# A change to a kernel

A Trainium2 kernel in raw Bass. Each change is traced through the code before it is run; then its result is given, and at the end why.

## The inputs

From the reference program:

~~~python
kernel_name = 'mk_cond_resid_d1_seqx_r2_0a40cd'
_drawn_inputs = setup_inputs
def setup_inputs(seed: int=0):
    np.random.seed(seed)
    _w = jnp.asarray
    def _rec_inputs():
        import jax
        import jax.numpy as jnp
        _rk = jax.random.key(seed)
        x = -0.000125 + 0.9999 * jax.random.normal(jax.random.fold_in(_rk, 1), (8, 512, 512), jnp.float32)
        _lenS = 512 - jax.random.randint(jax.random.fold_in(_rk, 7), (8,), 0, max(1, 512 // 4) + 1, jnp.int32)
        _lenS2 = 512 - jax.random.randint(jax.random.fold_in(_rk, 8), (8,), 0, max(1, 512 // 4) + 1, jnp.int32)
        cond_1024 = -0.00493535 + 1.00056 * jax.random.normal(jax.random.fold_in(_rk, 11), (8, 512), jnp.float32)
        return (x, cond_1024)
    x, cond_1024 = _rec_inputs()
    def _L0_cond_setup():
        import jax, jax.numpy as jnp
        import numpy as np
        INPUT_DIM = 512
        LATENT_DIM = 512
        key = jax.random.key(seed)
        ks = jax.random.split(key, 8)
        B, T = (64, 256)
        concat_dim = INPUT_DIM + LATENT_DIM
        s = lambda fan_in: 1.0 / np.sqrt(fan_in)
        return {'x': jax.random.normal(ks[0], (B, T, INPUT_DIM), dtype=jnp.float32), 'h0': jax.random.normal(ks[1], (B, LATENT_DIM), dtype=jnp.float32), 'w_W': jax.random.uniform(ks[2], (concat_dim, 2 * LATENT_DIM), jnp.float32, -s(concat_dim), s(concat_dim)), 'w_b': jax.random.uniform(ks[3], (2 * LATENT_DIM,), jnp.float32, -s(concat_dim), s(concat_dim)), 'wx_W': jax.random.uniform(ks[4], (INPUT_DIM, LATENT_DIM), jnp.float32, -s(INPUT_DIM), s(INPUT_DIM)), 'wx_b': jax.random.uniform(ks[5], (LATENT_DIM,), jnp.float32, -s(INPUT_DIM), s(INPUT_DIM)), 'wh_W': jax.random.uniform(ks[6], (LATENT_DIM, LATENT_DIM), jnp.float32, -s(LATENT_DIM), s(LATENT_DIM)), 'wh_b': jax.random.uniform(ks[7], (LATENT_DIM,), jnp.float32, -s(LATENT_DIM), s(LATENT_DIM))}
    _L0_cond_all = _L0_cond_setup()
    _L0_cond_in = {k: v for k, v in _L0_cond_all.items() if k in ('w_W', 'w_b', 'wx_W', 'wx_b', 'wh_W', 'wh_b')}
    del _L0_cond_all
    return {'x': x, 'cond_1024': cond_1024, 'L0_cond_w_W': _L0_cond_in['w_W'], 'L0_cond_w_b': _L0_cond_in['w_b'], 'L0_cond_wx_W': _L0_cond_in['wx_W'], 'L0_cond_wx_b': _L0_cond_in['wx_b'], 'L0_cond_wh_W': _L0_cond_in['wh_W'], 'L0_cond_wh_b': _L0_cond_in['wh_b']}
def setup_inputs(seed=0):
    import zlib
    import numpy as np
    out = dict(_drawn_inputs(seed))
    spreads = {}
    factors = {'L0_cond_w_b': 25.789, 'L0_cond_wx_b': 2.765, 'L0_cond_wh_b': 5.617}
    for name, (base, spread) in spreads.items():
        noise = np.random.default_rng([zlib.crc32(name.encode()), seed]).standard_normal(out[name].shape)
        drawn = base * np.exp(spread * noise) if base else spread * noise
        out[name] = jnp.asarray(drawn.astype(out[name].dtype))
    for name, factor in factors.items():
        out[name] = (out[name] * factor).astype(out[name].dtype)
    return out
~~~

## The kernel

This version passes the check below.

~~~python
import concourse.bass as bass
from concourse import mybir
from contextlib import ExitStack
F32 = mybir.dt.float32
BF16 = mybir.dt.bfloat16
ALU = mybir.AluOpType
ACT = mybir.ActivationFunctionType
AX = mybir.AxisListType
P = 128
Q = 32
def build(nc, x, h0, w_h, w_x, b_x, b_h, out):
    KC, T, B = x.shape[1], x.shape[2], x.shape[3]
    D = KC * P
    GATES = 3
    R, M, Z = range(GATES)
    N = GATES * D
    PARTS = 3
    STEPS = 16
    BLOCKS = T // STEPS
    TOK = STEPS * B
    UNITS = GATES * KC
    Y_HALF = STEPS // 2
    S = STEPS - 1
    TILES = P // Q
    GROUPS = ((R, M, Z),)
    GROUP_OF = {g: (n, group.index(g)) for n, group in enumerate(GROUPS) for g in group}
    x_list = [(u, k) for u in range(UNITS) for k in range(KC)]
    X_PER_STEP = len(x_list) // STEPS
    X_PLAN = [x_list[X_PER_STEP * s:X_PER_STEP * (s + 1)] for s in range(STEPS)]
    X_ENDS = [[u for u, k in plan if k == KC - 1] for plan in X_PLAN]
    PITCH = 2 * B + Q
    ctx = ExitStack()
    with ctx:
        def sb(name, shape, dt):
            return ctx.enter_context(nc.sbuf_tensor(name, shape, dt))
        def sem(name):
            return ctx.enter_context(nc.semaphore(name))
        x_sb = sb("x_sb", [P, KC, T * B], F32)
        wx = sb("wx", [P, KC, UNITS, P], F32)
        wh_rest = sb("wh_rest", [P, KC, N], F32)
        wh = sb("wh", [P, PARTS, KC, TILES, GATES, P], BF16)
        bias_x = sb("bias_x", [P, UNITS], F32)
        bias_h = sb("bias_h", [P, KC], F32)
        xg = sb("xg", [P, 2, STEPS, GATES, KC, B], F32)
        h = sb("h", [P, STEPS, KC, PARTS, B], F32)
        y = sb("y", [P, KC, STEPS, B], F32)
        terms = sb("terms", [P, GATES, KC, PITCH], F32)
        pre_r = sb("pre_r", [P, KC, B], F32)
        pre_z = sb("pre_z", [P, KC, B], F32)
        hm = sb("hm", [P, KC, B], F32)
        r_gate = sb("r_gate", [P, KC, B], F32)
        z_gate = sb("z_gate", [P, KC, B], F32)
        one_minus_z = sb("one_minus_z", [P, KC, B], F32)
        r_hm = sb("r_hm", [P, KC, B], F32)
        m_pre = sb("m_pre", [P, KC, B], F32)
        n_tanh = sb("n_tanh", [P, KC, B], F32)
        zn = sb("zn", [P, KC, B], F32)
        zh = sb("zh", [P, KC, B], F32)
        ps = ctx.enter_context(nc.psum_tensor("ps", [P, 8, 512], F32))
        X_BANK = 6
        h_flat = h[:, :, :, :, :].bitcast(BF16).rearrange("p s c a b -> p s c (a b)")
        def h_top(part, s):
            return h_flat[:, s, :, part * 2 * B + 1:(part + 1) * 2 * B:2]
        wh_flat = wh[:, :, :, :, :, :].rearrange("p a k j g n -> p a k (j g n)")
        def first_term(g):
            return B if g == M else 0
        def transposed(g):
            at = first_term(g) + B
            return terms[:, g, :, at:at + Q]
        def summed(g):
            at = first_term(g)
            return terms[:, g, :, at:at + (1 + PARTS) * B].rearrange("p c (s b) -> p c b s", b=B)
        def product_of(g):
            n, i = GROUP_OF[g]
            return ps[:, n, i * P:(i + 1) * P].rearrange("p (c q) -> p c q", q=Q)
        bias_loaded = sem("bias_loaded")
        h0_loaded = sem("h0_loaded")
        wh_loaded = [sem(f"wh_loaded{k}") for k in range(KC)]
        wx_loaded = sem("wx_loaded")
        x_loaded = sem("x_loaded")
        y_stored = sem("y_stored")
        first_cut = [sem(f"first_cut{k}") for k in range(KC)]
        next_cut = [sem(f"next_cut{k}") for k in range(KC)]
        rest_left = [sem(f"rest_left{k}") for k in range(KC)]
        start_rest = sem("start_rest")
        ps_cleared = sem("ps_cleared")
        group_done = [sem(f"group_done{n}") for n in range(len(GROUPS))]
        x_product = sem("x_product")
        turned = [sem(f"turned{g}") for g in range(GATES)]
        r_summed = sem("r_summed")
        z_summed = sem("z_summed")
        hm_ready = sem("hm_ready")
        r_ready = sem("r_ready")
        z_ready = sem("z_ready")
        r_hm_ready = sem("r_hm_ready")
        m_pre_ready = sem("m_pre_ready")
        tanh_ready = sem("tanh_ready")
        zh_ready = sem("zh_ready")
        zn_ready = sem("zn_ready")
        h_written = sem("h_written")
        rest1_written = sem("rest1_written")
        h_ready = sem("h_ready")
        x_placed = sem("x_placed")
        bh_placed = sem("bh_placed")
        xg_ready = sem("xg_ready")
        y_early = sem("y_early")
        y_late = sem("y_late")
        block = ctx.enter_context(nc.Block())
        def held(eng, value):
            return value if isinstance(value, int) else eng.snap(value)
        @block.sync
        def _(sp):
            sp.sem_inc(y_stored, 16)
            sp.dma_start(h[:, S, :, 0, :], h0).then_inc(h0_loaded, 16)
            sp.dma_start(bias_x[:, :], b_x).then_inc(bias_loaded, 16)
            sp.dma_start(bias_h[:, :], b_h).then_inc(bias_loaded, 16)
            x_flat = x.rearrange("p c t b -> p c (t b)")
            out_flat = out.rearrange("p c t b -> p c (t b)")
            def load_wh(k):
                sp.dma_start(wh_rest[:, k, :], w_h[:, k, :]).then_inc(wh_loaded[k], 16)
            for i in range(2):
                sp.dma_start(x_sb[:, :, i * TOK:(i + 1) * TOK], x_flat[:, :, i * TOK:(i + 1) * TOK])\
                    .then_inc(x_loaded, 16)
            for k in range(KC // 2):
                load_wh(k)
            for k in range(KC):
                sp.dma_start(wx[:, k, :, :], w_x[:, k, :, :]).then_inc(wx_loaded, 16)
            for k in range(KC // 2, KC):
                load_wh(k)
            with sp.Fori(2, BLOCKS) as i:
                sp.wait_ge(x_loaded, sp.snap(i * 16))
                cols = bass.ds(sp.snap(i * TOK), TOK)
                sp.dma_start(x_sb[:, :, cols], x_flat[:, :, cols]).then_inc(x_loaded, 16)
            sp.wait_ge(x_loaded, BLOCKS * 16)
            sp.sem_inc(x_loaded, 16)
            with sp.Fori(0, BLOCKS) as i:
                done = sp.snap(i + 2)
                sp.wait_ge(y_early, done)
                sp.wait_ge(y_late, done)
                sp.dma_start(out_flat[:, :, bass.ds(sp.snap(i * TOK), TOK)],
                             y[:, :, :, :].rearrange("p c t b -> p c (t b)")).then_inc(y_stored, 16)
            sp.wait_ge(y_stored, 16 * (BLOCKS + 1))
        @block.tensor
        def _(pe):
            def x_products(plan, i_next, unit0):
                for u, k in plan:
                    if k == 0 and not (isinstance(unit0, int) and unit0 + u < 2):
                        pe.wait_ge(xg_ready, unit0 + (u - 1))
                    cols = slice(0, TOK) if isinstance(i_next, int) else bass.ds(i_next * TOK, TOK)
                    mm = pe.matmul(ps[:, X_BANK + u % 2, 0:TOK], wx[:, k, u, :], x_sb[:, k, cols],
                                   start=(k == 0), stop=(k == KC - 1))
                    if k == KC - 1:
                        mm.then_inc(x_product, 1)
            def h_products(n, group, s):
                wide = len(group) * P
                for k in range(KC):
                    for part in range(PARTS):
                        for j in range(TILES):
                            at = (j * GATES + group[0]) * P
                            mm = pe.matmul(ps[Q * j:Q * j + PARTS * B, n, 0:wide],
                                           h_flat[:, s - 1 if s else S, k, 1::2],
                                           wh_flat[:, part, k, at:at + wide],
                                           start=(k == 0 and part == 0),
                                           stop=(k == KC - 1 and part == PARTS - 1),
                                           tile_position=(0, Q * j))
                mm.then_inc(group_done[n], 1)
            def step(t0, s):
                nxt = held(pe, t0 + (s + 1))
                pe.wait_ge(h_ready, nxt)
                for n, group in enumerate(GROUPS):
                    h_products(n, group, s)
            pe.wait_ge(x_loaded, 2 * 16)
            pe.wait_ge(wx_loaded, KC * 16)
            x_products(x_list, 0, 0)
            for k in range(KC):
                pe.wait_ge(first_cut[k], 1)
                pe.wait_ge(next_cut[k], PARTS - 1)
            pe.wait_ge(ps_cleared, 1)
            with nc.Fori(0, BLOCKS - 1, engines=(mybir.EngineType.PE,), hint_back_edge=True) as i:
                t0 = pe.snap(i * STEPS)
                nxt_block = pe.snap(i + 1)
                unit0 = pe.snap(i * UNITS + UNITS)
                pe.wait_ge(x_loaded, pe.snap(t0 + 3 * 16))
                for s in range(STEPS):
                    step(t0, s)
                    x_products(X_PLAN[s], nxt_block, unit0)
            for s in range(STEPS):
                step(STEPS * (BLOCKS - 1), s)
        @block.scalar
        def _(act):
            def empty(u, which, unit0):
                g, c = divmod(u, KC)
                act.wait_ge(bias_loaded, 2 * 16)
                act.wait_ge(x_product, unit0 + (u + 1))
                dst = xg[:, which, :, g, c, :].rearrange("p a t b -> p (a t) b")
                act.activation(dst, ps[:, X_BANK + u % 2, 0:TOK].rearrange("p (t b) -> p t b", b=B),
                               ACT.Identity, bias=bias_x[:, u:u + 1]).then_inc(xg_ready, 1)
            def step(t0, s, other, unit0, last):
                nxt = held(act, t0 + (s + 1))
                act.wait_ge(r_summed, nxt)
                act.activation(r_gate[:, :, :], pre_r[:, :, :], ACT.Sigmoid).then_inc(r_ready, 1)
                act.wait_ge(z_summed, nxt)
                act.activation(one_minus_z[:, :, :], pre_z[:, :, :], ACT.Sigmoid, scale=-1.0)
                act.activation(z_gate[:, :, :], pre_z[:, :, :], ACT.Sigmoid).then_inc(z_ready, 1)
                act.wait_ge(m_pre_ready, nxt)
                act.activation(n_tanh[:, :, :], m_pre[:, :, :], ACT.Tanh).then_inc(tanh_ready, 1)
                if not last:
                    for u in X_ENDS[s]:
                        empty(u, other, unit0)
            act.wait_ge(bias_loaded, 2 * 16)
            act.activation(n_tanh[:, :, 0], bias_h[:, :], ACT.Sigmoid)
            bh = bias_h[:, :].unsqueeze(2).to_broadcast([P, KC, B])
            act.activation(terms[:, M, :, B:2 * B], bh, ACT.Copy).then_inc(bh_placed, 1)
            def cut_part(part, k):
                act.wait_ge(rest_left[k], part)
                act.activation(wh[:, part, k].rearrange("p j g n -> p (j g n)"), wh_rest[:, k, :], ACT.Copy)\
                    .then_inc(next_cut[k], 1)
            for part, k in ((1, 0), (1, 1), (2, 0), (2, 1)):
                cut_part(part, k)
            cuts = {5: [(1, 2)], 8: [(1, 3), (2, 2)], 10: [(2, 3)]}
            for u in range(UNITS):
                empty(u, slice(0, 1), 0)
                for part, k in cuts.get(u, []):
                    cut_part(part, k)
            with nc.Fori(0, BLOCKS - 1, engines=(mybir.EngineType.Activation,), hint_back_edge=True) as i:
                t0 = act.snap(i * STEPS)
                other = bass.ds(act.snap((i + 1) % 2), 1)
                unit0 = act.snap(i * UNITS + UNITS)
                for s in range(STEPS):
                    step(t0, s, other, unit0, False)
            for s in range(STEPS):
                step(STEPS * (BLOCKS - 1), s, None, None, True)
        @block.vector
        def _(dve):
            def turn(g, nxt):
                dve.wait_ge(group_done[GROUP_OF[g][0]], nxt)
                dve.transpose(transposed(g), product_of(g)).then_inc(turned[g], 1)
            def sum_up(g, dst, done, nxt):
                dve.wait_ge(turned[g], nxt)
                dve.tensor_reduce(dst[:, :, :], summed(g), AX.X, ALU.add).then_inc(done, 1)
            def step(t0, i, s):
                nxt = held(dve, t0 + (s + 1))
                if s == 0:
                    dve.wait_ge(y_early, held(dve, i + 1))
                if s == Y_HALF:
                    dve.wait_ge(y_late, held(dve, i + 1))
                dve.wait_ge(x_placed, nxt)
                turn(R, nxt)
                sum_up(R, pre_r, r_summed, nxt)
                turn(M, nxt)
                sum_up(M, hm, hm_ready, nxt)
                turn(Z, nxt)
                dve.wait_ge(r_ready, nxt)
                dve.wait_ge(hm_ready, nxt)
                dve.tensor_tensor(r_hm[:, :, :], r_gate[:, :, :], hm[:, :, :], ALU.mult).then_inc(r_hm_ready, 1)
                sum_up(Z, pre_z, z_summed, nxt)
                dve.wait_ge(r_hm_ready, nxt)
                dve.tensor_tensor(m_pre[:, :, :], r_hm[:, :, :], terms[:, M, :, 0:B], ALU.add)\
                    .then_inc(m_pre_ready, 1)
                dve.wait_ge(tanh_ready, nxt)
                dve.tensor_tensor(zn[:, :, :], one_minus_z[:, :, :], n_tanh[:, :, :], ALU.mult).then_inc(zn_ready, 1)
                dve.wait_ge(zh_ready, nxt)
                dve.wait_ge(zn_ready, nxt)
                dve.tensor_tensor(h[:, s, :, 0, :], zn[:, :, :], zh[:, :, :], ALU.add).then_inc(h_written, 1)
                dve.wait_ge(h_written, nxt)
                dve.tensor_tensor(h[:, s, :, 1, :], h[:, s, :, 0, :], h_top(0, s), ALU.subtract)\
                    .then_inc(rest1_written, 1)
                dve.wait_ge(rest1_written, nxt)
                dve.tensor_tensor(h[:, s, :, 2, :], h[:, s, :, 1, :], h_top(1, s), ALU.subtract).then_inc(h_ready, 1)
            dve.memset(ps[:, 0:len(GROUPS), :], 0.0).then_inc(ps_cleared, 1)
            dve.wait_ge(h0_loaded, 16)
            dve.tensor_tensor(h[:, S, :, 1, :], h[:, S, :, 0, :], h_top(0, S), ALU.subtract).then_inc(start_rest, 1)
            dve.wait_ge(start_rest, 1)
            dve.tensor_tensor(h[:, S, :, 2, :], h[:, S, :, 1, :], h_top(1, S), ALU.subtract).then_inc(h_ready, 1)
            def take_off(part, k):
                dve.tensor_tensor(wh_rest[:, k, :], wh_rest[:, k, :], wh[:, part, k].rearrange("p j g n -> p (j g n)"),
                                  ALU.subtract).then_inc(rest_left[k], 1)
            for k in range(KC):
                dve.wait_ge(wh_loaded[k], 16)
                dve.tensor_copy(wh[:, 0, k].rearrange("p j g n -> p (j g n)"), wh_rest[:, k, :]).then_inc(first_cut[k], 1)
                dve.wait_ge(first_cut[k], 1)
                take_off(0, k)
                if k % 2:
                    for k1 in (k - 1, k):
                        dve.wait_ge(next_cut[k1], 1)
                        take_off(1, k1)
            dve.wait_ge(bh_placed, 1)
            with nc.Fori(0, BLOCKS - 1, engines=(mybir.EngineType.DVE,), hint_back_edge=True) as i:
                t0 = dve.snap(i * STEPS)
                for s in range(STEPS):
                    step(t0, i, s)
            for s in range(STEPS):
                step(STEPS * (BLOCKS - 1), BLOCKS - 1, s)
        @block.gpsimd
        def _(pool):
            def place_x(which, s):
                pool.tensor_copy(terms[:, :, :, 0:B],
                                 xg[:, which, s].rearrange("p a g c b -> p (a g) c b")).then_inc(x_placed, 1)
            def add_x(s0, base, early_or_late):
                cols = base + s0 * B
                xs = x_sb[:, :, cols:cols + Y_HALF * B] if isinstance(cols, int) else \
                    x_sb[:, :, bass.ds(cols, Y_HALF * B)]
                pool.tensor_tensor(y[:, :, s0:s0 + Y_HALF, :], xs.rearrange("p c (t b) -> p c t b", b=B),
                                   h[:, s0:s0 + Y_HALF, :, 0, :].rearrange("p t c b -> p c t b"), ALU.add)\
                    .then_inc(early_or_late, 1)
            def step(t0, s, this, other, unit0, last):
                nxt = held(pool, t0 + (s + 1))
                pool.wait_ge(z_ready, nxt)
                pool.tensor_tensor(zh[:, :, :], z_gate[:, :, :], h[:, s - 1 if s else S, :, 0, :], ALU.mult)\
                    .then_inc(zh_ready, 1)
                if s < S:
                    pool.wait_ge(m_pre_ready, nxt)
                    place_x(this, s + 1)
                elif not last:
                    pool.wait_ge(xg_ready, unit0 + UNITS)
                    pool.wait_ge(m_pre_ready, nxt)
                    place_x(other, 0)
                if s % Y_HALF == Y_HALF - 1:
                    if s == Y_HALF - 1:
                        pool.wait_ge(y_stored, held(pool, t0 + 16))
                    pool.wait_ge(x_loaded, 16)
                    pool.wait_ge(h_written, nxt)
                    add_x(s + 1 - Y_HALF, t0 * B, y_early if s < Y_HALF else y_late)
            pool.sem_inc(y_early, 1)
            pool.sem_inc(y_late, 1)
            pool.wait_ge(xg_ready, UNITS)
            place_x(slice(0, 1), 0)
            with nc.Fori(0, BLOCKS - 1, engines=(mybir.EngineType.Pool,), hint_back_edge=True) as i:
                t0 = pool.snap(i * STEPS)
                this = bass.ds(pool.snap(i % 2), 1)
                other = bass.ds(pool.snap((i + 1) % 2), 1)
                unit0 = pool.snap(i * UNITS + UNITS)
                for s in range(STEPS):
                    step(t0, s, this, other, unit0, False)
            final = slice((BLOCKS - 1) % 2, (BLOCKS - 1) % 2 + 1)
            for s in range(STEPS):
                step(STEPS * (BLOCKS - 1), s, final, None, None, True)
def kernel(x, cond_1024, L0_cond_w_W, L0_cond_w_b, L0_cond_wx_W, L0_cond_wx_b, L0_cond_wh_W, L0_cond_wh_b):
    import numpy as np
    import concourse.bacc as bacc
    from concourse.bass_utils import run_bass_kernel_spmd
    x, cond = np.asarray(x), np.asarray(cond_1024)
    w_W, wx_W, wh_W = np.asarray(L0_cond_w_W), np.asarray(L0_cond_wx_W), np.asarray(L0_cond_wh_W)
    w_b, wx_b, wh_b = np.asarray(L0_cond_w_b), np.asarray(L0_cond_wx_b), np.asarray(L0_cond_wh_b)
    B, T, D = x.shape
    KC = D // P
    J = P // Q
    def by_partition(a, axis):
        a = np.moveaxis(a, axis, 0)
        a = a.reshape(J, KC, Q, *a.shape[1:]).swapaxes(1, 2)
        return a.reshape(P, KC, *a.shape[3:])
    def gates(rz, m):
        return [rz[..., 0:D], m, rz[..., D:2 * D]]
    rows_h = by_partition(np.stack(gates(w_W[D:], wh_W), 1), 0)
    rows_x = by_partition(np.stack(gates(w_W[:D], wx_W), 1), 0)
    arrays = {
        "x": np.ascontiguousarray(by_partition(x, 2).transpose(0, 1, 3, 2)),
        "h0": np.ascontiguousarray(by_partition(cond, 1)),
        "w_h": np.ascontiguousarray(rows_h.reshape(P, KC, 3, J, P).transpose(0, 1, 3, 2, 4).reshape(P, KC, 3 * D)),
        "w_x": np.ascontiguousarray(rows_x.reshape(P, KC, 3, J, KC, Q).transpose(0, 1, 2, 4, 3, 5)
                                    .reshape(P, KC, 3 * KC, P)),
        "b_x": np.ascontiguousarray(by_partition(np.stack(gates(w_b, wx_b), 1), 0).transpose(0, 2, 1)
                                    .reshape(P, 3 * KC)),
        "b_h": np.ascontiguousarray(by_partition(wh_b, 0)),
    }
    nc = bacc.Bacc("TRN2", target_bir_lowering=False, num_devices=1)
    args = {n: nc.dram_tensor(f"in_{n}", a.shape, F32, kind="ExternalInput").ap() for n, a in arrays.items()}
    out = nc.dram_tensor("out_h", (P, KC, T, B), F32, kind="ExternalOutput").ap()
    build(nc, out=out, **args)
    r = run_bass_kernel_spmd(nc, [{f"in_{n}": a for n, a in arrays.items()}], core_ids=[0])
    got = r.results[0]["out_h"]
    got = got.reshape(J, Q, KC, T, B).transpose(4, 3, 0, 2, 1)
    return np.ascontiguousarray(got.reshape(B, T, D))
~~~

## The check

Each version is built for the chip and then run in the instruction-level simulator with its race detector on. The run must end, and the outputs must be finite and agree with the reference within bounds. A version can fail by a data race, a semaphore race, a deadlock, NaN or inf, wrong values, a read of memory that it has not written, or a refusal by the build. The simulator fills memory that was never written with NaN and refuses most reads of bytes that still belong to an earlier tile. The race detector takes semaphore waits and drains, with what follows from them, as order. Queue order serves between TensorE's matmuls and transposes, except in the row-tile case below; on another engine it does not order a compute instruction's write after an earlier compute instruction's read, whatever the distance. It also counts as data races, when nothing orders them, two engines on one PSUM bank and 32-partition quadrant, reads included; two matmuls from different row tiles of one tiling mode into one bank and quadrant; and two Pool instructions in which different Q7 cores both read or both write the same 16 partitions, the cores being counted from each operand's start partition. A wait on an engine's compute instruction covers its earlier compute instructions. Most reads of SBUF or PSUM bytes last written under another tensor's name are refused, padding included.

## Change 1, to the kernel above

~~~diff
--- before.py
+++ after.py
@@ -15,6 +15,9 @@
     R, M, Z = range(GATES)
     N = GATES * D
     PARTS = 3
+    HALVES = 2
+    HC = KC // HALVES
+    HB = HC * B
     STEPS = 16
     BLOCKS = T // STEPS
     TOK = STEPS * B
@@ -22,57 +25,61 @@
     Y_HALF = STEPS // 2
     S = STEPS - 1
     TILES = P // Q
-    GROUPS = ((R, M, Z),)
-    GROUP_OF = {g: (n, group.index(g)) for n, group in enumerate(GROUPS) for g in group}
+    RM = 2 * P
     x_list = [(u, k) for u in range(UNITS) for k in range(KC)]
     X_PER_STEP = len(x_list) // STEPS
     X_PLAN = [x_list[X_PER_STEP * s:X_PER_STEP * (s + 1)] for s in range(STEPS)]
     X_ENDS = [[u for u, k in plan if k == KC - 1] for plan in X_PLAN]
-    PITCH = 2 * B + Q
+    PITCH = B + Q
+    SLOTS = PARTS + 1
+    TRI = 3
+    REGION = HB * TRI
+    HALF = PARTS * REGION + 2
     ctx = ExitStack()
     with ctx:
         def sb(name, shape, dt):
             return ctx.enter_context(nc.sbuf_tensor(name, shape, dt))
         def sem(name):
             return ctx.enter_context(nc.semaphore(name))
+        def halves(name):
+            return [sem(f"{name}{o}") for o in range(HALVES)]
         x_sb = sb("x_sb", [P, KC, T * B], F32)
         wx = sb("wx", [P, KC, UNITS, P], F32)
         wh_rest = sb("wh_rest", [P, KC, N], F32)
-        wh = sb("wh", [P, PARTS, KC, TILES, GATES, P], BF16)
+        wh = sb("wh", [P, PARTS, KC, N], BF16)
         bias_x = sb("bias_x", [P, UNITS], F32)
         bias_h = sb("bias_h", [P, KC], F32)
         xg = sb("xg", [P, 2, STEPS, GATES, KC, B], F32)
-        h = sb("h", [P, STEPS, KC, PARTS, B], F32)
+        h_0 = sb("h_0", [P, KC, B], F32)
+        h = sb("h", [P, STEPS, HALVES, HALF], F32)
         y = sb("y", [P, KC, STEPS, B], F32)
-        terms = sb("terms", [P, GATES, KC, PITCH], F32)
         pre_r = sb("pre_r", [P, KC, B], F32)
-        pre_z = sb("pre_z", [P, KC, B], F32)
-        hm = sb("hm", [P, KC, B], F32)
-        r_gate = sb("r_gate", [P, KC, B], F32)
-        z_gate = sb("z_gate", [P, KC, B], F32)
-        one_minus_z = sb("one_minus_z", [P, KC, B], F32)
-        r_hm = sb("r_hm", [P, KC, B], F32)
-        m_pre = sb("m_pre", [P, KC, B], F32)
-        n_tanh = sb("n_tanh", [P, KC, B], F32)
-        zn = sb("zn", [P, KC, B], F32)
-        zh = sb("zh", [P, KC, B], F32)
+        pre_z = sb("pre_z", [P, HALVES, HC, B], F32)
+        m_by = sb("m_by", [P, HALVES, HB, 2], F32)
+        m_add = sb("m_add", [P, HALVES, HB, 2], F32)
+        m_pre = sb("m_pre", [P, HALVES, HB, 2], F32)
+        h_by = sb("h_by", [P, HALVES, HB, TRI], F32)
+        warm = sb("warm", [P, KC], F32)
         ps = ctx.enter_context(nc.psum_tensor("ps", [P, 8, 512], F32))
-        X_BANK = 6
-        h_flat = h[:, :, :, :, :].bitcast(BF16).rearrange("p s c a b -> p s c (a b)")
-        def h_top(part, s):
-            return h_flat[:, s, :, part * 2 * B + 1:(part + 1) * 2 * B:2]
-        wh_flat = wh[:, :, :, :, :, :].rearrange("p a k j g n -> p a k (j g n)")
-        def first_term(g):
-            return B if g == M else 0
-        def transposed(g):
-            at = first_term(g) + B
-            return terms[:, g, :, at:at + Q]
-        def summed(g):
-            at = first_term(g)
-            return terms[:, g, :, at:at + (1 + PARTS) * B].rearrange("p c (s b) -> p c b s", b=B)
-        def product_of(g):
-            n, i = GROUP_OF[g]
-            return ps[:, n, i * P:(i + 1) * P].rearrange("p (c q) -> p c q", q=Q)
+        RM_BANK, R_TERMS, M_TERMS, Z_BANK, X_BANK = 0, 1, 2, 3, 5
+        def terms(g):
+            return ps[:, R_TERMS + g, 0:KC * PITCH].rearrange("p (c w) -> p c w", w=PITCH)
+        def mid(part, s, o):
+            at = 1 + part * REGION
+            return h[:, s, o, at:at + REGION].rearrange("p (i w) -> p i w", w=TRI)[:, :, 1]
+        h_bf = h[:, :, :, :].bitcast(BF16)
+        def mid_top(part, s, o):
+            at = 2 * (1 + part * REGION)
+            return h_bf[:, s, o, at:at + 2 * REGION].rearrange("p (i w) -> p i w", w=2 * TRI)[:, :, 3]
+        def parts_of(s, k):
+            o, ci = divmod(k, HC)
+            at = 2 * (1 + TRI * ci + 1) + 1
+            step = 2 * TRI * HC
+            return h_bf[:, s, o, at:at + step * (PARTS * B - 1) + 1:step]
+        def by_chunk(a, slot):
+            return a[:, :, :, slot].rearrange("p o (b c) -> p o c b", c=HC)
+        def z_slots(o):
+            return ps[:, Z_BANK + o, 0:HC * SLOTS * B].rearrange("p (c s b) -> p c s b", c=HC, s=SLOTS)
         bias_loaded = sem("bias_loaded")
         h0_loaded = sem("h0_loaded")
         wh_loaded = [sem(f"wh_loaded{k}") for k in range(KC)]
@@ -82,27 +89,30 @@
         first_cut = [sem(f"first_cut{k}") for k in range(KC)]
         next_cut = [sem(f"next_cut{k}") for k in range(KC)]
         rest_left = [sem(f"rest_left{k}") for k in range(KC)]
-        start_rest = sem("start_rest")
+        start_h = sem("start_h")
         ps_cleared = sem("ps_cleared")
-        group_done = [sem(f"group_done{n}") for n in range(len(GROUPS))]
+        constants = sem("constants")
+        rm_done = sem("rm_done")
+        z_done = halves("z_done")
         x_product = sem("x_product")
-        turned = [sem(f"turned{g}") for g in range(GATES)]
+        r_turned = sem("r_turned")
+        m_turned = sem("m_turned")
         r_summed = sem("r_summed")
-        z_summed = sem("z_summed")
-        hm_ready = sem("hm_ready")
+        hm_summed = sem("hm_summed")
+        z_summed = halves("z_summed")
         r_ready = sem("r_ready")
-        z_ready = sem("z_ready")
-        r_hm_ready = sem("r_hm_ready")
-        m_pre_ready = sem("m_pre_ready")
-        tanh_ready = sem("tanh_ready")
-        zh_ready = sem("zh_ready")
-        zn_ready = sem("zn_ready")
-        h_written = sem("h_written")
-        rest1_written = sem("rest1_written")
-        h_ready = sem("h_ready")
-        x_placed = sem("x_placed")
+        z_ready = halves("z_ready")
+        m_pre_ready = halves("m_pre_ready")
+        tanh_ready = halves("tanh_ready")
+        h_written = halves("h_written")
+        rest1_written = halves("rest1_written")
+        h_ready = halves("h_ready")
+        xr_placed = sem("xr_placed")
+        xz_placed = sem("xz_placed")
+        xm_placed = sem("xm_placed")
         bh_placed = sem("bh_placed")
         xg_ready = sem("xg_ready")
+        xg_turned = sem("xg_turned")
         y_early = sem("y_early")
         y_late = sem("y_late")
         block = ctx.enter_context(nc.Block())
@@ -111,7 +121,7 @@
         @block.sync
         def _(sp):
             sp.sem_inc(y_stored, 16)
-            sp.dma_start(h[:, S, :, 0, :], h0).then_inc(h0_loaded, 16)
+            sp.dma_start(h_0[:, :, :], h0).then_inc(h0_loaded, 16)
             sp.dma_start(bias_x[:, :], b_x).then_inc(bias_loaded, 16)
             sp.dma_start(bias_h[:, :], b_h).then_inc(bias_loaded, 16)
             x_flat = x.rearrange("p c t b -> p c (t b)")
@@ -151,24 +161,38 @@
                                    start=(k == 0), stop=(k == KC - 1))
                     if k == KC - 1:
                         mm.then_inc(x_product, 1)
-            def h_products(n, group, s):
-                wide = len(group) * P
-                for k in range(KC):
+            def rm_products(ks, s):
+                for k in ks:
                     for part in range(PARTS):
                         for j in range(TILES):
-                            at = (j * GATES + group[0]) * P
-                            mm = pe.matmul(ps[Q * j:Q * j + PARTS * B, n, 0:wide],
-                                           h_flat[:, s - 1 if s else S, k, 1::2],
-                                           wh_flat[:, part, k, at:at + wide],
+                            mm = pe.matmul(ps[Q * j:Q * j + PARTS * B, RM_BANK, 0:RM],
+                                           parts_of(s - 1 if s else S, k),
+                                           wh[:, part, k, j * RM:(j + 1) * RM],
                                            start=(k == 0 and part == 0),
                                            stop=(k == KC - 1 and part == PARTS - 1),
                                            tile_position=(0, Q * j))
-                mm.then_inc(group_done[n], 1)
+                return mm
+            def z_products(o, s):
+                for ci in range(HC):
+                    col = 2 * D + (HC * o + ci) * P
+                    for k in range(KC):
+                        for part in range(PARTS):
+                            mm = pe.matmul(ps[:, Z_BANK + o, ci * SLOTS * B:(ci * SLOTS + PARTS) * B],
+                                           wh[:, part, k, col:col + P], parts_of(s - 1 if s else S, k),
+                                           start=(ci == 0 and k == 0 and part == 0),
+                                           stop=(ci == HC - 1 and k == KC - 1 and part == PARTS - 1),
+                                           skip_group_check=True)
+                return mm
             def step(t0, s):
                 nxt = held(pe, t0 + (s + 1))
-                pe.wait_ge(h_ready, nxt)
-                for n, group in enumerate(GROUPS):
-                    h_products(n, group, s)
+                pe.wait_ge(m_turned, nxt)
+                pe.wait_ge(h_ready[0], nxt)
+                rm_products(range(HC), s)
+                pe.wait_ge(h_ready[1], nxt)
+                rm_products(range(HC, KC), s).then_inc(rm_done, 1)
+                pe.wait_ge(xz_placed, nxt)
+                for o in range(HALVES):
+                    z_products(o, s).then_inc(z_done[o], 1)
             pe.wait_ge(x_loaded, 2 * 16)
             pe.wait_ge(wx_loaded, KC * 16)
             x_products(x_list, 0, 0)
@@ -195,26 +219,51 @@
                 dst = xg[:, which, :, g, c, :].rearrange("p a t b -> p (a t) b")
                 act.activation(dst, ps[:, X_BANK + u % 2, 0:TOK].rearrange("p (t b) -> p t b", b=B),
                                ACT.Identity, bias=bias_x[:, u:u + 1]).then_inc(xg_ready, 1)
-            def step(t0, s, other, unit0, last):
+            def place_xr(which, s):
+                act.activation(terms(R)[:, :, 0:B], xg[:, which, s, R].rearrange("p a c b -> p (a c) b"), ACT.Copy)\
+                    .then_inc(xr_placed, 1)
+            def place_xz(which, s):
+                dst = ps[:, Z_BANK:Z_BANK + HALVES, 0:HC * SLOTS * B] \
+                    .rearrange("p o (c s b) -> p o c s b", c=HC, s=SLOTS)[:, :, :, PARTS, :]
+                src = xg[:, which, s, Z].rearrange("p a (o c) b -> p (a o) c b", c=HC)
+                act.activation(dst, src, ACT.Copy).then_inc(xz_placed, 1)
+            def update(o, nxt):
+                act.wait_ge(z_summed[o], nxt)
+                act.activation(h_by[:, o, :, 2].rearrange("p (b c) -> p c b", c=HC), pre_z[:, o, :, :], ACT.Sigmoid)\
+                    .then_inc(z_ready[o], 1)
+            def new(o, s, nxt):
+                act.wait_ge(m_pre_ready[o], nxt)
+                n_twice = h[:, s - 1 if s else S, o, 1:1 + REGION].rearrange("p (i w) -> p i w", w=TRI)[:, :, 0::2]
+                act.activation(n_twice, m_pre[:, o, :, 1].unsqueeze(2).to_broadcast([P, HB, 2]), ACT.Tanh)\
+                    .then_inc(tanh_ready[o], 1)
+            def step(t0, s, this, other, unit0, last):
                 nxt = held(act, t0 + (s + 1))
                 act.wait_ge(r_summed, nxt)
-                act.activation(r_gate[:, :, :], pre_r[:, :, :], ACT.Sigmoid).then_inc(r_ready, 1)
-                act.wait_ge(z_summed, nxt)
-                act.activation(one_minus_z[:, :, :], pre_z[:, :, :], ACT.Sigmoid, scale=-1.0)
-                act.activation(z_gate[:, :, :], pre_z[:, :, :], ACT.Sigmoid).then_inc(z_ready, 1)
-                act.wait_ge(m_pre_ready, nxt)
-                act.activation(n_tanh[:, :, :], m_pre[:, :, :], ACT.Tanh).then_inc(tanh_ready, 1)
+                act.activation(by_chunk(m_by, 1), pre_r[:, :, :].rearrange("p (o c) b -> p o c b", c=HC), ACT.Sigmoid)\
+                    .then_inc(r_ready, 1)
+                update(0, nxt)
+                new(0, s, nxt)
+                update(1, nxt)
+                new(1, s, nxt)
                 if not last:
                     for u in X_ENDS[s]:
                         empty(u, other, unit0)
+                if s < S:
+                    place_xr(this, s + 1)
+                    place_xz(this, s + 1)
+                elif not last:
+                    act.wait_ge(xg_ready, unit0 + UNITS)
+                    act.sem_inc(xg_turned, 1)
+                    place_xr(other, 0)
+                    place_xz(other, 0)
             act.wait_ge(bias_loaded, 2 * 16)
-            act.activation(n_tanh[:, :, 0], bias_h[:, :], ACT.Sigmoid)
+            act.activation(warm[:, :], bias_h[:, :], ACT.Sigmoid)
+            act.wait_ge(ps_cleared, 1)
             bh = bias_h[:, :].unsqueeze(2).to_broadcast([P, KC, B])
-            act.activation(terms[:, M, :, B:2 * B], bh, ACT.Copy).then_inc(bh_placed, 1)
+            act.activation(terms(M)[:, :, 0:B], bh, ACT.Copy).then_inc(bh_placed, 1)
             def cut_part(part, k):
                 act.wait_ge(rest_left[k], part)
-                act.activation(wh[:, part, k].rearrange("p j g n -> p (j g n)"), wh_rest[:, k, :], ACT.Copy)\
-                    .then_inc(next_cut[k], 1)
+                act.activation(wh[:, part, k, :], wh_rest[:, k, :], ACT.Copy).then_inc(next_cut[k], 1)
             for part, k in ((1, 0), (1, 1), (2, 0), (2, 1)):
                 cut_part(part, k)
             cuts = {5: [(1, 2)], 8: [(1, 3), (2, 2)], 10: [(2, 3)]}
@@ -222,62 +271,101 @@
                 empty(u, slice(0, 1), 0)
                 for part, k in cuts.get(u, []):
                     cut_part(part, k)
+            act.wait_ge(xg_ready, UNITS)
+            place_xr(slice(0, 1), 0)
+            place_xz(slice(0, 1), 0)
             with nc.Fori(0, BLOCKS - 1, engines=(mybir.EngineType.Activation,), hint_back_edge=True) as i:
                 t0 = act.snap(i * STEPS)
+                this = bass.ds(act.snap(i % 2), 1)
                 other = bass.ds(act.snap((i + 1) % 2), 1)
                 unit0 = act.snap(i * UNITS + UNITS)
                 for s in range(STEPS):
-                    step(t0, s, other, unit0, False)
+                    step(t0, s, this, other, unit0, False)
+            final = slice((BLOCKS - 1) % 2, (BLOCKS - 1) % 2 + 1)
             for s in range(STEPS):
-                step(STEPS * (BLOCKS - 1), s, None, None, True)
+                step(STEPS * (BLOCKS - 1), s, final, None, None, True)
         @block.vector
         def _(dve):
-            def turn(g, nxt):
-                dve.wait_ge(group_done[GROUP_OF[g][0]], nxt)
-                dve.transpose(transposed(g), product_of(g)).then_inc(turned[g], 1)
-            def sum_up(g, dst, done, nxt):
-                dve.wait_ge(turned[g], nxt)
-                dve.tensor_reduce(dst[:, :, :], summed(g), AX.X, ALU.add).then_inc(done, 1)
+            def turn(g, done):
+                dve.transpose(terms(g)[:, :, B:B + Q],
+                              ps[:, RM_BANK, g * P:(g + 1) * P].rearrange("p (c q) -> p c q", q=Q)).then_inc(done, 1)
+            def summed(g):
+                return terms(g)[:, :, 0:(1 + PARTS) * B].rearrange("p c (s b) -> p c b s", b=B)
+            def sum_z(o, nxt):
+                dve.wait_ge(z_done[o], nxt)
+                dve.tensor_reduce(pre_z[:, o, :, :], z_slots(o).rearrange("p c s b -> p c b s"), AX.X, ALU.add)\
+                    .then_inc(z_summed[o], 1)
+            def mix_m(o):
+                dve.tensor_tensor_scan(m_pre[:, o].rearrange("p i w -> p (i w)"),
+                                       m_by[:, o].rearrange("p i w -> p (i w)"),
+                                       m_add[:, o].rearrange("p i w -> p (i w)"), 0.0, ALU.mult, ALU.add)\
+                    .then_inc(m_pre_ready[o], 1)
+            def mix_h(o, s, nxt):
+                dve.wait_ge(z_ready[o], nxt)
+                dve.wait_ge(tanh_ready[o], nxt)
+                dve.tensor_tensor_scan(h[:, s, o, 0:REGION], h_by[:, o].rearrange("p i w -> p (i w)"),
+                                       h[:, s - 1 if s else S, o, 1:1 + REGION], 0.0, ALU.mult, ALU.add)\
+                    .then_inc(h_written[o], 1)
+            def write_rest1(o, s, nxt):
+                dve.wait_ge(h_written[o], nxt)
+                dve.tensor_tensor(mid(1, s, o), mid(0, s, o), mid_top(0, s, o), ALU.subtract)\
+                    .then_inc(rest1_written[o], 1)
+            def write_rest2(o, s, nxt):
+                dve.wait_ge(rest1_written[o], nxt)
+                dve.tensor_tensor(mid(2, s, o), mid(1, s, o), mid_top(1, s, o), ALU.subtract).then_inc(h_ready[o], 1)
             def step(t0, i, s):
                 nxt = held(dve, t0 + (s + 1))
                 if s == 0:
                     dve.wait_ge(y_early, held(dve, i + 1))
                 if s == Y_HALF:
                     dve.wait_ge(y_late, held(dve, i + 1))
-                dve.wait_ge(x_placed, nxt)
-                turn(R, nxt)
-                sum_up(R, pre_r, r_summed, nxt)
-                turn(M, nxt)
-                sum_up(M, hm, hm_ready, nxt)
-                turn(Z, nxt)
+                dve.wait_ge(rm_done, nxt)
+                turn(R, r_turned)
+                turn(M, m_turned)
+                dve.wait_ge(xr_placed, nxt)
+                dve.wait_ge(r_turned, nxt)
+                dve.tensor_reduce(pre_r[:, :, :], summed(R), AX.X, ALU.add).then_inc(r_summed, 1)
+                dve.wait_ge(m_turned, held(dve, t0 + (s + 2)))
+                dve.tensor_reduce(by_chunk(m_add, 0), summed(M).rearrange("p (o c) b s -> p o c b s", c=HC),
+                                  AX.X, ALU.add).then_inc(hm_summed, 1)
+                sum_z(0, nxt)
+                dve.wait_ge(xm_placed, nxt)
+                dve.wait_ge(hm_summed, nxt)
                 dve.wait_ge(r_ready, nxt)
-                dve.wait_ge(hm_ready, nxt)
-                dve.tensor_tensor(r_hm[:, :, :], r_gate[:, :, :], hm[:, :, :], ALU.mult).then_inc(r_hm_ready, 1)
-                sum_up(Z, pre_z, z_summed, nxt)
-                dve.wait_ge(r_hm_ready, nxt)
-                dve.tensor_tensor(m_pre[:, :, :], r_hm[:, :, :], terms[:, M, :, 0:B], ALU.add)\
-                    .then_inc(m_pre_ready, 1)
-                dve.wait_ge(tanh_ready, nxt)
-                dve.tensor_tensor(zn[:, :, :], one_minus_z[:, :, :], n_tanh[:, :, :], ALU.mult).then_inc(zn_ready, 1)
-                dve.wait_ge(zh_ready, nxt)
-                dve.wait_ge(zn_ready, nxt)
-                dve.tensor_tensor(h[:, s, :, 0, :], zn[:, :, :], zh[:, :, :], ALU.add).then_inc(h_written, 1)
-                dve.wait_ge(h_written, nxt)
-                dve.tensor_tensor(h[:, s, :, 1, :], h[:, s, :, 0, :], h_top(0, s), ALU.subtract)\
-                    .then_inc(rest1_written, 1)
-                dve.wait_ge(rest1_written, nxt)
-                dve.tensor_tensor(h[:, s, :, 2, :], h[:, s, :, 1, :], h_top(1, s), ALU.subtract).then_inc(h_ready, 1)
-            dve.memset(ps[:, 0:len(GROUPS), :], 0.0).then_inc(ps_cleared, 1)
+                mix_m(0)
+                sum_z(1, nxt)
+                mix_m(1)
+                mix_h(0, s, nxt)
+                write_rest1(0, s, nxt)
+                write_rest2(0, s, nxt)
+                mix_h(1, s, nxt)
+                write_rest1(1, s, nxt)
+                write_rest2(1, s, nxt)
+            dve.memset(ps[:, RM_BANK:M_TERMS + 1, :], 0.0).then_inc(ps_cleared, 1)
+            dve.memset(h[:, :, :, :], 0.0).then_inc(start_h, 1)
+            dve.memset(m_by[:, :, :, :], 0.0).then_inc(constants, 1)
+            dve.memset(h_by[:, :, :, :], 0.0).then_inc(constants, 1)
+            dve.wait_ge(constants, 2)
+            dve.memset(h_by[:, :, :, 1], -1.0).then_inc(constants, 1)
+            dve.wait_ge(constants, 3)
+            dve.sem_inc(m_turned, 1)
             dve.wait_ge(h0_loaded, 16)
-            dve.tensor_tensor(h[:, S, :, 1, :], h[:, S, :, 0, :], h_top(0, S), ALU.subtract).then_inc(start_rest, 1)
-            dve.wait_ge(start_rest, 1)
-            dve.tensor_tensor(h[:, S, :, 2, :], h[:, S, :, 1, :], h_top(1, S), ALU.subtract).then_inc(h_ready, 1)
+            dve.wait_ge(start_h, 1)
+            for o in range(HALVES):
+                dve.tensor_copy(mid(0, S, o).rearrange("p (b c) -> p c b", c=HC),
+                                h_0[:, HC * o:HC * (o + 1), :]).then_inc(start_h, 1)
+            dve.wait_ge(start_h, 3)
+            for o in range(HALVES):
+                dve.tensor_tensor(mid(1, S, o), mid(0, S, o), mid_top(0, S, o), ALU.subtract).then_inc(start_h, 1)
+            dve.wait_ge(start_h, 5)
+            for o in range(HALVES):
+                dve.tensor_tensor(mid(2, S, o), mid(1, S, o), mid_top(1, S, o), ALU.subtract).then_inc(h_ready[o], 1)
             def take_off(part, k):
-                dve.tensor_tensor(wh_rest[:, k, :], wh_rest[:, k, :], wh[:, part, k].rearrange("p j g n -> p (j g n)"),
-                                  ALU.subtract).then_inc(rest_left[k], 1)
+                dve.tensor_tensor(wh_rest[:, k, :], wh_rest[:, k, :], wh[:, part, k, :], ALU.subtract)\
+                    .then_inc(rest_left[k], 1)
             for k in range(KC):
                 dve.wait_ge(wh_loaded[k], 16)
-                dve.tensor_copy(wh[:, 0, k].rearrange("p j g n -> p (j g n)"), wh_rest[:, k, :]).then_inc(first_cut[k], 1)
+                dve.tensor_copy(wh[:, 0, k, :], wh_rest[:, k, :]).then_inc(first_cut[k], 1)
                 dve.wait_ge(first_cut[k], 1)
                 take_off(0, k)
                 if k % 2:
@@ -293,38 +381,41 @@
                 step(STEPS * (BLOCKS - 1), BLOCKS - 1, s)
         @block.gpsimd
         def _(pool):
-            def place_x(which, s):
-                pool.tensor_copy(terms[:, :, :, 0:B],
-                                 xg[:, which, s].rearrange("p a g c b -> p (a g) c b")).then_inc(x_placed, 1)
+            def place_xm(which, s):
+                for o in range(HALVES):
+                    placed = pool.tensor_copy(m_add[:, o, :, 1].rearrange("p (b c) -> p c b", c=HC),
+                                              xg[:, which, s, M, HC * o:HC * (o + 1), :]
+                                              .rearrange("p a c b -> p (a c) b"))
+                placed.then_inc(xm_placed, 1)
             def add_x(s0, base, early_or_late):
                 cols = base + s0 * B
-                xs = x_sb[:, :, cols:cols + Y_HALF * B] if isinstance(cols, int) else \
-                    x_sb[:, :, bass.ds(cols, Y_HALF * B)]
-                pool.tensor_tensor(y[:, :, s0:s0 + Y_HALF, :], xs.rearrange("p c (t b) -> p c t b", b=B),
-                                   h[:, s0:s0 + Y_HALF, :, 0, :].rearrange("p t c b -> p c t b"), ALU.add)\
-                    .then_inc(early_or_late, 1)
+                for c in range(KC):
+                    o, ci = divmod(c, HC)
+                    xs = x_sb[:, c, cols:cols + Y_HALF * B] if isinstance(cols, int) else \
+                        x_sb[:, c, bass.ds(cols, Y_HALF * B)]
+                    at = 1 + TRI * ci + 1
+                    hs = h[:, s0:s0 + Y_HALF, o, at:at + TRI * HC * (B - 1) + 1:TRI * HC]
+                    last = pool.tensor_tensor(y[:, c, s0:s0 + Y_HALF, :], xs.rearrange("p (t b) -> p t b", b=B), hs, ALU.add)
+                last.then_inc(early_or_late, 1)
             def step(t0, s, this, other, unit0, last):
                 nxt = held(pool, t0 + (s + 1))
-                pool.wait_ge(z_ready, nxt)
-                pool.tensor_tensor(zh[:, :, :], z_gate[:, :, :], h[:, s - 1 if s else S, :, 0, :], ALU.mult)\
-                    .then_inc(zh_ready, 1)
-                if s < S:
-                    pool.wait_ge(m_pre_ready, nxt)
-                    place_x(this, s + 1)
-                elif not last:
+                if s == S and not last:
                     pool.wait_ge(xg_ready, unit0 + UNITS)
-                    pool.wait_ge(m_pre_ready, nxt)
-                    place_x(other, 0)
+                if s < S or not last:
+                    pool.wait_ge(m_pre_ready[0], nxt)
+                    pool.wait_ge(m_pre_ready[1], nxt)
+                    place_xm(this if s < S else other, (s + 1) % STEPS)
                 if s % Y_HALF == Y_HALF - 1:
                     if s == Y_HALF - 1:
                         pool.wait_ge(y_stored, held(pool, t0 + 16))
                     pool.wait_ge(x_loaded, 16)
-                    pool.wait_ge(h_written, nxt)
+                    pool.wait_ge(h_written[0], nxt)
+                    pool.wait_ge(h_written[1], nxt)
                     add_x(s + 1 - Y_HALF, t0 * B, y_early if s < Y_HALF else y_late)
             pool.sem_inc(y_early, 1)
             pool.sem_inc(y_late, 1)
             pool.wait_ge(xg_ready, UNITS)
-            place_x(slice(0, 1), 0)
+            place_xm(slice(0, 1), 0)
             with nc.Fori(0, BLOCKS - 1, engines=(mybir.EngineType.Pool,), hint_back_edge=True) as i:
                 t0 = pool.snap(i * STEPS)
                 this = bass.ds(pool.snap(i % 2), 1)
@@ -353,10 +444,12 @@
         return [rz[..., 0:D], m, rz[..., D:2 * D]]
     rows_h = by_partition(np.stack(gates(w_W[D:], wh_W), 1), 0)
     rows_x = by_partition(np.stack(gates(w_W[:D], wx_W), 1), 0)
+    rm_cols = rows_h[:, :, 0:2].reshape(P, KC, 2, J, P).swapaxes(2, 3).reshape(P, KC, 2 * D)
+    z_cols = rows_h[:, :, 2].reshape(P, KC, J, KC, Q).swapaxes(2, 3).reshape(P, KC, D)
     arrays = {
         "x": np.ascontiguousarray(by_partition(x, 2).transpose(0, 1, 3, 2)),
         "h0": np.ascontiguousarray(by_partition(cond, 1)),
-        "w_h": np.ascontiguousarray(rows_h.reshape(P, KC, 3, J, P).transpose(0, 1, 3, 2, 4).reshape(P, KC, 3 * D)),
+        "w_h": np.ascontiguousarray(np.concatenate([rm_cols, z_cols], 2)),
         "w_x": np.ascontiguousarray(rows_x.reshape(P, KC, 3, J, KC, Q).transpose(0, 1, 2, 4, 3, 5)
                                     .reshape(P, KC, 3 * KC, P)),
         "b_x": np.ascontiguousarray(by_partition(np.stack(gates(w_b, wx_b), 1), 0).transpose(0, 2, 1)
~~~

### Trace

1. The diff, hunk by hunk.
 - Constants: HC=2, HB=16, PITCH=40, SLOTS=4, TRI=3, REGION=48, HALF=146; GROUPS goes.
 - Buffers: `h` becomes [P,16,2,146], and `m_pre` [P,2,16,2]; new `h_0`, `m_by`, `m_add`, `h_by`, `warm`; `terms` moves from SBUF to PSUM banks 1 (R) and 2 (M); RM products use bank 0, Z banks 3 and 4, x products 5 and 6.
 - Semaphores: many split per half; `x_placed` becomes `xr_placed`, `xz_placed`, `xm_placed`; new `rm_done`, `z_done`, `constants`, `xg_turned`.
 - PE: `rm_products` in column tiles; `z_products` with stationary weights.
 - ACT: places x for R and Z in PSUM, writes r, z and tanh into scan operands.
 - DVE: two scans replace the elementwise chain; start-up memsets.
 - Pool: `place_xm`, and `add_x` per chunk. Host: `w_h` column order.

2. Host order against products. `rm_cols` is (j, gate, 128), and `rm_products` takes `j * RM:(j + 1) * RM`, so tile j yields R at 0:128 and M at 128:256, as `turn` reads. `z_cols` is (c, j, q), and `col = 2 * D + (HC * o + ci) * P` makes output partition 32j+q. Both match the layout of `by_partition`.

3. Scan algebra. For m: element 0 has multiplier 0 and adds hm; element 1 gives r*hm + x. For h: 0 and n give n; -1 and h give h-n; z and n give z(h-n)+n, the same value as (1-z)n+zh. The output goes to 0:48, element 3i+2, and `mid(0)` is 1+3i+1 = 3i+2. The last i=15 gives 47; tanh writes indices 1+3i and 3+3i, ending at 48, inside 146. Part 2 reaches 97+48=145. `parts_of` steps 12 bf16 elements, and 8*12=96 is one region; its largest index for ci=1 is 11+276=287 of 292. The indices agree.

4. First reads. Could NaN enter from the spare places of `h` or `m_by`? `memset(h...)`, `memset(m_by...)` and `memset(h_by...)` cover them, with `constants` waited at 2 before the -1 column. RM rows 24–31 of each quadrant come from the memset of banks 0–2, and PE waits on `ps_cleared`. Nothing unwritten is read here.

5. Z accumulation. `start` is set only at ci=0, k=0, part=0. The Trainium skill's PSUM page states that such a matmul clears bits over the bank and leaves data, so the x value in slot 3 survives, and ci=1 overwrites on clear bits, then adds. Columns are 0:24 and 32:56, with x at 24:32 and 56:64. The sum is right.

6. Z bank sharing. Can ACT's `place_xz` for step s+1 meet DVE's `sum_z`? ACT has waited in `new(1, s, nxt)` on `m_pre_ready[1]`, which DVE raises after both `sum_z`. PE then has `pe.wait_ge(xz_placed, nxt)` before `z_products`. These waits order banks 3 and 4.

7. RM bank. PE waits `m_turned >= s+1` before overwriting bank 0; DVE's `sem_inc(m_turned, 1)` gives 1 for step 0, and each M turn adds one. Since R turns before M on DVE, waiting on M covers it. Bank 0 is ordered, and the increments are too: the turn that makes 2 needs `rm_done`, which needs m_turned at 1.

8. Bank 1, R terms. ACT writes it by `activation(terms(R)[:, :, 0:B], ...)`, columns 0:8 of each 40. DVE writes it by `dve.transpose(terms(g)[:, :, B:B + Q], ...)`, columns 8:40. Both cover all 128 partitions. The bytes differ, but the bank and quadrants are the same; the skill's PSUM page states that two engines on one bank and quadrant collide at any address. What orders them at step 0? DVE runs:
 `dve.wait_ge(rm_done, nxt)`
 `turn(R, r_turned)`
 `turn(M, m_turned)`
 `dve.wait_ge(xr_placed, nxt)`.
 The wait for ACT stands after the transpose. Does `rm_done` = 1 carry it? PE passes `x_products`, whose last wait is `xg_ready >= 10` for u=11; then `first_cut`, `next_cut` and `ps_cleared`; then `m_turned` and `h_ready`. ACT's last `next_cut` follows u=10. After that ACT still has `empty(11)`, its wait on `xg_ready` at 12, and `place_xr`. PE's `xz_placed` wait comes only after `rm_done`. So no path leads from `place_xr` at step 0 to the first R transpose.
 In the other direction, ACT's `place_xr` there waits on nothing that DVE raises after the transpose. The pair is unordered.

9. A middle step, s=5. PE starts RM after `h_ready[1]`=6, from step 4's `mix_h(1)`, which needed `tanh_ready[1]`=5. ACT issues `place_xr(this, 5)` after that tanh. DVE's turn after `rm_done`=6 still has no wait on `xr_placed`=6. With step 5's R reduction ACT is later ordered, but not the transpose. The pair recurs each step, the block edge included: at s=15 ACT additionally waits `xg_ready` before placing, and the last block repeats step 5's shape.

10. Bank 2, M terms, by contrast: ACT's `bh_placed` write happens once, and DVE has `dve.wait_ge(bh_placed, 1)` before its loop. ACT in turn waited `ps_cleared` before writing. That one closes.

11. Other accesses. Pool overwrites `m_add` slot 1 after both `m_pre_ready`; ACT overwrites `m_by` after `new(1)`'s wait; DVE rewrites `m_pre` after `tanh_ready`; `h_by` is rewritten after a later DVE `z_summed`. `h[s]` is rewritten after `y_early`/`y_late`, and Pool's reads of the middle elements do not overlap ACT's tanh bytes. These are ordered.

12. Legality and waiting. Each DVE instruction reads at most one PSUM tensor, Pool touches none, and PSUM writes are fp32. The first round resolves: PE needs m_turned=1 and h_ready=1, both given at start; ACT needs `r_summed`, which needs `xr_placed`=1, given before the loop. No cycle appears.

13. Weighing. The arithmetic, layouts and counts hold, and no hang shows. The unordered pair in step 8 exists on every schedule at the first recurrent step: ACT's `place_xr` and DVE's R transpose in bank 1, with the `xr_placed` wait placed one stage too late. The forecast is a data race report of the PSUM bank kind.

Verdict before the run: it fails with a data race (chance of passing: 5 in 100).

### Result

The version failed with a data race.

~~~text
PsumBankConflict: PSUM bank conflict (core 0): DVE WRITE(ps) and the earlier Activation WRITE(ps) both use PSUM bank 1, partitions 0-31, and nothing orders them: the earlier instruction is Activation instruction #23 and engine DVE is only synchronized with Activation instructions through #21.
Prior Instruction I-3589 : ACT Activation wait:S[xg_ready]>=12 out=[dt.float32@ps_set+512:[[4096, 128], [40, 4], [1, 8]]] in=[dt.float32@xg_set:[[3072, 128], [1, 32]], 0, 1, 0] func=ActivationFunctionType.Copy  update:S[xr_placed]++1
Current Instruction I-4398 : DVE StreamTranspose wait:S[rm_done]>=R[DVE_tmp_4395] out=[dt.float32@ps_set+520:[[4096, 128], [40, 4], [1, 32]]] in=[dt.float32@ps_set:[[4096, 128], [1, 128]]]  update:S[r_turned]++1
~~~

## Trying a fix

Step 8 found this: Activation #23, `xr_placed`++, is step 0's `place_xr` at ps+512; the DVE StreamTranspose at ps+520 is `turn(R, r_turned)`, waiting only on `rm_done`. DVE knows Activation through #21. The `xr_placed` wait must precede that transpose, at every step.

~~~diff
--- before.py
+++ after.py
@@ -321,7 +321,7 @@
                     dve.wait_ge(y_late, held(dve, i + 1))
                 dve.wait_ge(rm_done, nxt)
+                dve.wait_ge(xr_placed, nxt)
                 turn(R, r_turned)
                 turn(M, m_turned)
-                dve.wait_ge(xr_placed, nxt)
                 dve.wait_ge(r_turned, nxt)
                 dve.tensor_reduce(pre_r[:, :, :], summed(R), AX.X, ALU.add).then_inc(r_summed, 1)
~~~

Every R transpose now follows its `place_xr`, and the next `place_xr` already follows `r_summed`, so bank 1 is ordered both ways in both step forms. No cycle arises: ACT's placement for step s+1 needs only step s's DVE results and its own `xg_ready`. Counts stay the same. The remaining risk is a fault hidden behind the first stop, such as interleaved accesses to `h` or accumulation beside the placed Z terms; recounting those showed disjoint bytes and ordered banks. Chance of passing: 77 in 100.

The patched version passed the check.

The run confirms that the moved wait cures the race: the check reports neither a deadlock nor a second fault; the patched version was not run on a chip. It gives up the overlap of `place_xr` with both transposes, though `turn(M, m_turned)` uses bank 2. The forecast's "needs only step s's DVE results and its own `xg_ready`" is false: `empty` may stand before `place_xr`, with `act.wait_ge(x_product, unit0 + (u + 1))`, which PE raises.

## Why change 1 failed

The rule is that two engines on one PSUM bank and 32-partition quadrant need an order even where their columns are disjoint. It comes from the check, and the PSUM page of the Trainium skill says to guard by bank and quadrant, not address.

Before the change `dve.wait_ge(x_placed, nxt)` stood ahead of `turn(R, nxt)`, and the terms lay in SBUF, where this bank rule does not apply.

On a chip, by the same page, colliding accesses raise `PSUM_COLLISION`, and colliding ACT or DVE writes are mostly dropped.

The trace in hindsight. Step 8 decided it: the shared bank, and no path through `rm_done`. Step 9's "The pair recurs each step" rests on the same placement of the wait and was not shown by a message of its own, since the first run stopped at one pair.

Step 9's "PE starts RM after `h_ready[1]`=6" is false: `rm_products(range(HC), s)` starts after `h_ready[0]`, and only the second half waits on `h_ready[1]`. `rm_done` still comes after both, so the finding stands.

Step 3's sums recount correctly: 97+48=145 and 11+276=287. The passing run of the patched version agrees with steps 3, 5, 7 and 12 on values, accumulation, bank 0 order and the absence of a hang.

To carry over. When a change moves a buffer into PSUM, check that each wait stands before the first access by another engine to the same bank and quadrant, even where the columns differ, and not merely before the instruction that reads the data.
